# A change to a kernel

A Trainium2 kernel in raw Bass. Each change is traced through the code before it is run; then its result is given, and at the end why.

## The inputs

The reference program's inputs, by name, type and shape:

~~~text
x: float32 [4, 512, 128]
ctx_1024: float32 [4, 77, 128]
fside_SxS2_0: float32 [512, 77]
L0_xattn_Wq: float32 [128, 128]
L0_xattn_bq: float32 [128]
L0_xattn_Wk: float32 [128, 128]
L0_xattn_Wv: float32 [128, 128]
L0_xattn_Wo: float32 [128, 128]
L0_xattn_bo: float32 [128]
L0_xattn_scale_mul_log: float32 [1, 16, 1, 1]
L0_ffn_Wr: float32 [128, 8]
L0_ffn_W1: float32 [8, 128, 256]
L0_ffn_W2: float32 [8, 256, 128]
L0_ffn_W3: float32 [8, 128, 256]
L1_xattn_ln_g: float32 [128]
L1_xattn_ln_b: float32 [128]
L1_xattn_cln_g: float32 [128]
L1_xattn_cln_b: float32 [128]
L1_xattn_Wq: float32 [128, 1024]
L1_xattn_Wkv: float32 [128, 128]
L1_xattn_Wo: float32 [1024, 128]
L1_xattn_Wff1: float32 [128, 1024]
L1_xattn_Wff2: float32 [512, 128]
L1_ffn_W1: float32 [8, 128, 512]
L1_ffn_b1: float32 [8, 512]
L1_ffn_W2: float32 [8, 512, 128]
L1_ffn_b2: float32 [8, 128]
L1_ffn_Wr: float32 [128, 8]
L1_ffn_br: float32 [8]
~~~

## The kernel

This version passes the check below. Parts that the changes do not touch are left out, as marked.

~~~python
from contextlib import ExitStack
import numpy as np
import concourse.bass as bass
from concourse import mybir
F32 = mybir.dt.float32
F32R = mybir.dt.float32r
BF16 = mybir.dt.bfloat16
I32 = mybir.dt.int32
U32 = mybir.dt.uint32
ACT = mybir.ActivationFunctionType
ALU = mybir.AluOpType
AX = mybir.AxisListType.X
P = 128
EPS = 1e-5
NORM_FLOOR = 1e-24
MAX_LOG_SCALE = float(np.log(100.0))
NCONST = 4
def bass_xattn_moe_two_layers(nc, x_in, ctx_in, bias_in, Wq0, bq0, Wk0, Wv0, Wo0, bo0, scale_log,
                              Wr0, W1_0, W2_0, W3_0, ln_g, ln_b, cln_g, cln_b, Wq1, Wkv1, Wo1,
                              Wff1, Wff2, W1_1, b1_1, W2_1, b2_1, Wr1, br1, out):
    NBATCH, SEQ, D = x_in.shape
    KEYS = ctx_in.shape[1]
    H = scale_log.shape[1]
# ... lines 24 to 27 left out
    FF = Wff2.shape[0]
    T = NBATCH * SEQ
    NT = T // P
    TPB = SEQ // P
    HK = H * KEYS
    CH = -(-HK // P)
    HKP = CH * P
    G = 4
    NG = H // G
    GK = G * KEYS
    VW = HD0 + 1
    HB = 6
    BANK_AT = range(0, H, HB)
    BANK_HEADS = [min(HB, H - h) for h in BANK_AT]
    BANK_PARTS = [[(g, max(h, g * G), min(h + n, g * G + G)) for g in range(NG) if max(h, g * G) < min(h + n, g * G + G)]
                  for h, n in zip(BANK_AT, BANK_HEADS)]
    CHUNK_HEADS = [(c * P // KEYS, min(-(-(c + 1) * P // KEYS), H)) if c else (0, H) for c in range(CH)]
    ROW = D + 1
    NJ = 2 * T // P + E - 1
    REGION = T
    SLOTS = E * REGION + E * P
    NOWHERE = 1 << 20
    XB = 8
    PB = 4
    assert XB == NT // 2 and D == P and H * HD0 == P and G * 4 * HD0 == P and F0 * 2 == F1 == 512 and TPB == 4 and FF == 512
    def at(i):
        return bass.ds(i, 1)
    with ExitStack() as ctx:
        def sb(name, shape, dt=F32):
            return ctx.enter_context(nc.sbuf_tensor(name, shape, dt))
        def sem(name):
            return ctx.enter_context(nc.semaphore(name))
        x = sb("x", [P, NT, D])
        with ExitStack() as early:
            def sb_early(name, shape, dt=F32):
                return early.enter_context(nc.sbuf_tensor(name, shape, dt))
            keys0 = sb_early("keys0", [P, NBATCH, HK], F32R)
            qT_both = sb_early("qT", [P, 2, NG * P], F32R)
        qT = [qT_both[:, 0], qT_both[:, 1]]
        w2b = sb("w2b", [P, E, F1 // P, D])
        vals1 = sb("vals1", [P, NBATCH, CH, D])
# ... lines 69 to 80 left out
        prob = [pp[:, 0, :], pp[:, 1, :]]
        probT = [pp[:, 2, :], pp[:, 3, :]]
        ident = sb("ident", [P, P])
# ... lines 84 to 86 left out
        upper = sb("upper", [P, P], BF16)
        ones_b = sb("ones_b", [P, P], BF16)
        mhalf = sb("mhalf", [P, NBATCH * H])
        iota8 = sb("iota8", [P, E])
# ... lines 91 to 97 left out
        ones1 = sb("ones1", [1, E])
        zeros_b = sb("zeros_b", [1, HB * KEYS], BF16)
        empty = sb("empty", [P, 4, ROW])
        ctx_sb = sb("ctx_sb", [KEYS, NBATCH, D])
        ctxT = sb("ctxT", [P, NBATCH * KEYS])
        bias_sb = sb("bias_sb", [P, TPB, KEYS])
        wk0 = sb("wk0", [P, D])
        wv0 = sb("wv0", [P, D])
        wq0 = sb("wq0", [P, D])
# ... lines 107 to 143 left out
        def two(name, shape, dt=F32):
            t = sb(name, [shape[0], 2] + shape[1:], dt)
            return [t[:, 0], t[:, 1]]
        st0, mv0 = sb("st0", [P, NT, 6]), sb("mv0", [P, NT, 2])
        ve0, rs0 = sb("ve0", [P, NT]), sb("rs0", [P, NT])
        stA, mvA, veA, rsA, xnA = two("stA", [P, 6]), two("mvA", [P, 2]), two("veA", [P, 1]), two("rsA", [P, 1]), two("xnA", [P, D])
        stD, mvD, veD, rsD = two("stD", [P, 6]), two("mvD", [P, 2]), two("veD", [P, 1]), two("rsD", [P, 1])
        xT = two("xT", [P, P])
# ... lines 152 to 155 left out
        on, oT = two("on", [P, D]), two("oT", [P, P])
        pays = sb("pays", [P, PB, 2, ROW])
        pay = [pays[:, i] for i in range(PB)]
# ... lines 159 to 162 left out
        picks, before = two("picks", [P, E], BF16), two("before", [P, E], BF16)
# ... lines 164 to 189 left out
        ps = ctx.enter_context(nc.psum_tensor("ps", [P, 8, 512], F32))
        S = [ps[:, k, :] for k in range(3)]
        TP = [ps[:, 3, :], ps[:, 4, :]]
        MA, MC, MD = ps[:, 5, :], ps[:, 6, :], ps[:, 7, :]
        rows = [nc.dram_tensor(f"rows{l}", (SLOTS, ROW), F32, kind="Internal").ap() for l in range(2)]
        ys = [nc.dram_tensor(f"ys{l}", (2 * T, D), F32, kind="Internal").ap() for l in range(2)]
# ... lines 196 to 199 left out
        class Stage:
            def __init__(self, tag, names, again=None):
                self.s, self.base = {}, {}
                for n in names:
                    name, self.base[n] = again[n] if again and n in again else (None, 0)
                    self.s[n] = sem(f"{n}_{tag}") if name is None else name
            def __getitem__(self, n):
                return self.s[n]
            def count(self, n, v):
                return self.base[n] + v
        BOTH = ["bnA", "mvA", "veA", "rsA", "xnA", "TxA", "xT", "S", "mx", "sub", "exp", "TP0", "PT0", "TP1", "TP2",
                "PT2", "AV", "rden", "xa", "bnD", "mvD", "veD", "rsD", "xnD", "Tx2", "x2T", "route", "top", "topi",
                "oh", "picks", "bef", "rank", "rsel", "slotf", "slot"]
        ONLY0 = ["q", "qb", "qsq", "qss", "qsm", "qr", "qn", "hi", "lo", "Tq", "qT", "on", "To", "oT", "Wo", "seed", "subA", "mark", "clear"]
        ONLY1 = ["c1", "comb", "ffg", "th", "gg", "ffh", "fo", "den", "norm", "scr"]
        MOE = ["back", "Tx", "xsT", "up", "act1", "act2", "Th", "hT", "down", "y"]
        ONCE = {"margin": 1, "cnt": 1, "plan": 9, "sched": 1, "g1": 1, "gates": 3, "zero": 1}
        PRO0 = {"ctxT": 1, "ctxTs": 1, "k": 1, "ksq": 1, "kss": 1, "ksm": 1, "kr": 11, "krs": 1, "kn": 1, "khi": 1,
                "klo": 1, "kT": NBATCH, "keys0": NBATCH, "v": 1, "vT": 1, "vblk": 2, "vblko": 2, "vtp": NBATCH * CH,
                "vals0": NBATCH * 3, "ones": 1, "scl": 1, "scm": 1,
                "cbn": 1, "cmv": 1, "cve": 1, "crs": 1, "cn": 1, "cT": 1, "cTs": 1, "kv1": 2, "kT1": 1, "vT1": 1,
                "wqT": 2, "wqTs": 2, "fk": H, "keys1": H}
        PRO1 = ["fv", "foldT", "fT", "vals1", "vals1o"]
        STATS = ["bnA", "mvA", "veA", "rsA"]
        att0 = Stage("a", BOTH + ONLY0)
        again = {n: (att0[n], NT // 4 if n in STATS else NT) for n in BOTH}
        again.update({n: (att0[o], NT) for n, o in zip(ONLY1, ONLY0)})
        A = [att0, Stage("a", BOTH + ONLY1, again)]
        moe0 = Stage("m", MOE + list(ONCE))
        again = {n: (moe0[n], NJ) for n in MOE}
        again.update({n: (moe0[n], c) for n, c in ONCE.items()})
        M = [moe0, Stage("m", MOE + list(ONCE) + ["fin", "fin0"], again)]
        pro = Stage("p", PRO0)
        pro1 = Stage("p", PRO1, {n: (pro[o], PRO0[o]) for n, o in zip(PRO1, list(PRO0))})
        ld = {n: sem(f"ld_{n}") for n in ("x", "ctx", "q", "o", "moe0", "l1", "l1b", "moe1", "bias")}
        filled = [sem("filled0"), sem("filled1")]
# ... lines 236 to 241 left out
        def sent_count(l, t):
            return 32 * (l * NT // PB + t // PB + 1)
        def ring_uses(k):
            return -(-(NJ - k) // XB)
        def sentb_count(l, j):
            return 16 * (l * ring_uses(j % XB) + j // XB + 1)
        def xs_count(l, j):
            return 16 * (l * ring_uses(j % XB) + j // XB + 1)
        LAG = (8, 8)
        FILLS = SLOTS // P // 4
        S01 = ps[:, 0:2, 0:HB * KEYS].rearrange("p b (h k) -> p b h k", k=KEYS)
        S2 = ps[:, 2, 0:(H - 2 * HB) * KEYS].rearrange("p (h k) -> p h k", k=KEYS)
        AV0 = MC[:, 0:H * VW].rearrange("p (h v) -> p h v", h=H)
        RANK = MD[:, 2 * P + E:2 * P + 2 * E]
        FOLD = [S[0], S[1], S[2], TP[0]]
        def row_of(ap, n):
            return ap.rearrange("(a n) -> a n", a=1).to_broadcast([P, n])
        block = ctx.enter_context(nc.Block())
        @block.sync
        def _(sp):
# ... lines 262 to 269 left out
            sp.dma_start(wo1[:, :, :], Wo1.rearrange("(k p) d -> p k d", p=P)).then_inc(ld["l1"], 16)
            for n, v in enumerate((ln_g, ln_b, cln_g, cln_b)):
                sp.dma_start(gb[:, n:n + 1], v.rearrange("(c a) -> c a", a=1)).then_inc(ld["l1"], 16)
            sp.wait_ge(const, 1)
# ... lines 274 to 321 left out
        def _(pool):
# ... lines 323 to 328 left out
            pool.memset(upper[:, :], 1.0)
            pool.memset(ones_b[:, :], 1.0)
            pool.memset(ones_f[:, :], 1.0)
            pool.memset(before[0], 0.0)
            pool.memset(ones1[:, :], 1.0)
            pool.memset(zeros_b[:, :], 0.0)
            pool.memset(mhalf[:, :], -0.5)
            pool.memset(pp[:, :, HK:HKP], 0.0)
# ... lines 337 to 366 left out
            def values():
                pool.wait_ge(pro["vT"], pro.count("vT", 1))
                for b in range(0, NBATCH, 2):
                    if b == 2:
                        pool.wait_ge(pro["kT"], pro.count("kT", NBATCH))
                    pool.tensor_tensor(vblk[b][:, 0:HK].rearrange("p (h k) -> p h k", h=H),
                                       mask16[:, :].unsqueeze(2).to_broadcast([P, H, KEYS]),
                                       vT0[:, b * KEYS:(b + 1) * KEYS].unsqueeze(1).to_broadcast([P, H, KEYS]),
                                       ALU.mult).then_inc(pro["vblk"], 1)
            def step0(i):
                a = A[0]
                t = i - 6
                if 0 <= t < NT:
                    s = t % 2
                    pool.wait_ge(a["veD"], a.count("veD", t + 1))
                    pool.tensor_tensor(rsD[s], veD[s], mhalf[:, 0:1], ALU.pow).then_inc(a["rsD"], 1)
                if i < NT // 4:
                    pool.wait_ge(a["veA"], a.count("veA", i + 1))
                    pool.tensor_tensor(rs0[:, 4 * i:4 * i + 4], ve0[:, 4 * i:4 * i + 4], mhalf[:, 0:4], ALU.pow).then_inc(a["rsA"], 1)
                t = i - 4
                if 0 <= t < NT:
                    s = t % 2
                    pool.tensor_tensor(x[:, t, :], x[:, t, :], bo_bc[:, :], ALU.add)
                t = i - 7
                if 0 <= t < NT:
                    s = t % 2
                    if t == 0:
                        pool.wait_ge(filled[0], 16 * FILLS)
                    if t >= PB:
                        pool.wait_ge(sent[t % PB], sent_count(0, t - PB))
                    pool.tensor_copy(pay[t % PB][:, :, D:ROW].bitcast(I32), dest[:, t, :].unsqueeze(2)).then_inc(a["mark"], 1)
                    pool.wait_ge(a["mark"], a.count("mark", t + 1))
                    pool.wait_ge(a["slot"], a.count("slot", t + 1))
                    for k in range(2):
                        pool.indirect_dma_start(rows[0][:, :], bass.IndirectOffsetOnAxis(slot[t % PB][:, k:k + 1], 0), pay[t % PB][:, k, :], None,
                                                bounds_check=SLOTS - 1, oob_is_err=False).then_inc(sent[t % PB], 16)
                t = i - 1
                if 0 <= t < NT:
                    s = t % 2
                    pool.wait_ge(a["qsm"], a.count("qsm", t + 1))
                    pool.tensor_tensor(qr[s], qsm[s], mhalf[:, 0:H], ALU.pow).then_inc(a["qr"], 1)
            def step1(i):
                a = A[1]
                t = i - 5
                if 0 <= t < NT:
                    s = t % 2
                    pool.wait_ge(a["rden"], a.count("rden", t + 1))
                    pool.wait_ge(a["comb"], a.count("comb", min(t + 4, NT)))
                    p3 = prob[s][:, 0:HK].rearrange("p (h k) -> p h k", h=H)
                    pool.tensor_tensor(p3, p3, rden[s].unsqueeze(2).to_broadcast([P, H, KEYS]), ALU.mult).then_inc(a["norm"], 1)
                t = i - 8
                if 0 <= t < NT:
                    s = t % 2
                    if t == 0:
                        pool.wait_ge(filled[1], 16 * FILLS)
                    pool.wait_ge(a["slot"], a.count("slot", t + 1))
                    for k in range(2):
                        pool.indirect_dma_start(rows[1][:, :], bass.IndirectOffsetOnAxis(slot[t % PB][:, k:k + 1], 0), pay[t % PB][:, k, :], None,
                                                bounds_check=SLOTS - 1, oob_is_err=False).then_inc(sent[t % PB], 16)
                t = i - 2
                if 0 <= t < NT:
                    s = t % 2
                    pool.wait_ge(a["veA"], a.count("veA", t + 1))
                    pool.tensor_tensor(rsA[s], veA[s], mhalf[:, 0:1], ALU.pow).then_inc(a["rsA"], 1)
                t = i - 6
                if 0 <= t < NT:
                    s = t % 2
                    pool.wait_ge(a["veD"], a.count("veD", t + 1))
                    pool.tensor_tensor(rsD[s], veD[s], mhalf[:, 0:1], ALU.pow).then_inc(a["rsD"], 1)
                t = i - 2
                if 0 <= t < NT:
                    s = t % 2
                    pool.wait_ge(a["rsA"], a.count("rsA", t + 1))
                    pool.tensor_scalar(xnA[s], x[:, t, :], mvA[s][:, 0:1], rsA[s], ALU.subtract, ALU.mult).then_inc(a["xnA"], 1)
            def moe(l):
                m = M[l]
                def send(j):
                    pool.wait_ge(m["y"], m.count("y", j + 1))
                    pool.wait_ge(m["back"], m.count("back", j + 1))
                    pool.indirect_dma_start(ys[l][:, :], bass.IndirectOffsetOnAxis(back[j % XB][:, 0:1], 0),
                                            ysb[j % 2], None, bounds_check=2 * T - 1,
                                            oob_is_err=False).then_inc(sentb[j % XB], 16)
                for j in range(NJ + 3):
                    if j >= 3:
# ... lines 451 to 456 left out
            for l in range(2):
                for i in range(NT + LAG[l]):
                    step0(i) if l == 0 else step1(i)
                    if l == 0 and i == 0:
                        values()
                moe(l)
        @block.scalar
        def _(act):
# ... lines 465 to 496 left out
            def values(n0, n1):
                for n in range(n0, n1):
                    b, g = n // 3, n % 3
                    w = min(4, CH - 4 * g)
                    act.wait_ge(pro["vtp"], pro.count("vtp", b * CH + 4 * g + w))
                    act.copy(vals0[:, b, 4 * g:4 * g + w, :, 0:HD0],
                             TP[n % 2][:, 0:w * P].rearrange("p (c h d) -> p c h d", c=w, h=H)).then_inc(pro["vals0"], 1)
            def step0(i):
                a = A[0]
                t = i - 3
                if 0 <= t < NT:
                    s = t % 2
                    act.wait_ge(a["TxA"], a.count("TxA", t + 1))
                    act.copy(xT[s], MA[:, 0:P]).then_inc(a["xT"], 1)
                t = i - 8
                if 0 <= t < NT:
                    s = t % 2
                    act.wait_ge(a["To"], a.count("To", t + 1))
                    act.copy(oT[s], MC[:, 2 * P:3 * P]).then_inc(a["oT"], 1)
                t = i - 7
                if 0 <= t < NT:
                    s = t % 2
                    act.wait_ge(a["TP0"], a.count("TP0", t + 1))
                    act.copy(probT[s][:, 0:4 * P], TP[0]).then_inc(a["PT0"], 1)
                    act.wait_ge(a["TP1"], a.count("TP1", t + 1))
                    act.copy(probT[s][:, 4 * P:8 * P], TP[1])
                    act.wait_ge(a["TP2"], a.count("TP2", t + 1))
                    act.copy(probT[s][:, 8 * P:HKP], TP[0][:, 0:HKP - 8 * P]).then_inc(a["PT2"], 1)
                t = i - 3
                if 0 <= t < NT:
                    s = t % 2
                    act.wait_ge(a["qb"], a.count("qb", t + 1))
                    act.activation(qsq[s], qb[s], ACT.Square).then_inc(a["qsq"], 1)
                t = i - 5
                if 0 <= t < NT:
                    s = t % 2
                    act.wait_ge(a["Tq"], a.count("Tq", t + 1))
                    act.copy(qT[s], MA[:, :]).then_inc(a["qT"], 1)
                t = i - 5
                if 0 <= t < NT:
                    tile_bias = bias_sb[:, t % TPB, :]
                    act.wait_ge(a["clear"], a.count("clear", 2 * t + 1))
                    act.copy(S01, tile_bias.unsqueeze(1).unsqueeze(1).to_broadcast([P, 2, HB, KEYS]))
                    act.wait_ge(a["clear"], a.count("clear", 2 * t + 2))
                    act.copy(S2, tile_bias.unsqueeze(1).to_broadcast([P, H - 2 * HB, KEYS])).then_inc(a["seed"], 1)
                t = i - 6
                if 0 <= t < NT:
                    s = t % 2
                    act.wait_ge(a["sub"], a.count("sub", t + 1))
                    act.activation(prob[s][:, 0:HK], prob[s][:, 0:HK], ACT.Exp).then_inc(a["exp"], 1)
                t = i - 4
                if 0 <= t < NT:
                    s = t % 2
                    act.wait_ge(a["qn"], a.count("qn", t + 1))
                    act.copy(qsplit[s][:, :, 0, :, :].bitcast(F32R),
                             qn[s].rearrange("p (h d) -> p h d", h=H).unsqueeze(2).to_broadcast([P, H, 2, HD0])).then_inc(a["hi"], 1)
                t = i - 8
                if 0 <= t < NT:
                    s = t % 2
                    act.wait_ge(a["Tx2"], a.count("Tx2", t + 1))
                    act.copy(x2T[s], MD[:, P:2 * P]).then_inc(a["x2T"], 1)
            def step1(i):
                a = A[1]
                t = i - 7
                if 0 <= t < NT:
                    s = t % 2
                    act.wait_ge(a["TP1"], a.count("TP1", t + 1))
                    act.copy(probT[s][:, 4 * P:8 * P], TP[1])
                    act.wait_ge(a["TP0"], a.count("TP0", t + 1))
                    act.copy(probT[s][:, 0:4 * P], TP[0]).then_inc(a["PT0"], 1)
                t = i - 8
                if 0 <= t < NT:
                    s = t % 2
                    act.wait_ge(a["Tx2"], a.count("Tx2", t + 1))
                    act.copy(x2T[s], MD[:, P:2 * P]).then_inc(a["x2T"], 1)
                t = i - 4
                if 0 <= t < NT:
                    s = t % 2
                    act.wait_ge(a["TxA"], a.count("TxA", t + 1))
                    act.activation(xT[s], MA[:, 0:P], ACT.Identity, bias=gb[:, 1:2], scale=gb[:, 0:1]).then_inc(a["xT"], 1)
                t = i - 6
                if 0 <= t < NT:
                    s = t % 2
                    act.wait_ge(a["TP2"], a.count("TP2", t + 1))
                    act.copy(probT[s][:, 8 * P:HKP], TP[0][:, 0:HKP - 8 * P]).then_inc(a["PT2"], 1)
                t = i - 4
                if 0 <= t < NT:
                    s = t % 2
                    act.wait_ge(a["ffg"], a.count("ffg", t + 1))
                    act.activation(ffbuf[s], MA[:, :], ACT.Tanh, scale=0.5).then_inc(a["th"], 1)
                t = i - 5
                if 0 <= t < NT:
                    s = t % 2
                    act.wait_ge(a["sub"], a.count("sub", t + 1))
                    act.activation(prob[s][:, 0:HK], prob[s][:, 0:HK], ACT.Exp).then_inc(a["exp"], 1)
            def fold(h0, h1):
                for h in range(h0, h1):
                    act.wait_ge(pro1["fv"], pro1.count("fv", h + 1))
                    act.copy(pp[:, :, h * KEYS:(h + 1) * KEYS],
                             FOLD[h % 4][:, 0:NBATCH * KEYS].rearrange("p (b k) -> p b k", b=NBATCH)).then_inc(pro1["foldT"], 1)
# ... lines 597 to 623 left out
            for l in range(2):
                if l == 1:
                    act.wait_ge(ld["l1b"], 16 * 4)
                for i in range(NT + LAG[l]):
                    step0(i) if l == 0 else step1(i)
                    if l == 0 and i in (3, 4):
                        values(6 * (i - 3), 6 * (i - 2))
                    if l == 0 and i == NT - 1 + 7:
                        fold(0, 4)
                    if l == 0 and i == NT + 7:
                        fold(4, 8)
                act.wait_ge(M[l]["margin"], M[l].count("margin", 1))
# ... lines 636 to 649 left out
        def _(dve):
# ... lines 651 to 703 left out
            def keys_and_values():
                dve.wait_ge(const, NCONST)
                for b in range(NBATCH):
                    dve.wait_ge(pro["kT"], pro.count("kT", b + 1))
                    src = (S[2], MC, TP[0], TP[1])[b]
                    for g in range(NG):
                        ins = dve.tensor_tensor(keys0[:, b, g * GK:(g + 1) * GK].rearrange("p (h k) -> p h k", h=G),
                                          src[:, g * KEYS:(g + 1) * KEYS].unsqueeze(1).to_broadcast([P, G, KEYS]),
                                          mask4[:, :].unsqueeze(2).to_broadcast([P, G, KEYS]),
                                          ALU.mult)
                    ins.then_inc(pro["keys0"], 1)
                dve.wait_ge(pro["vT"], pro.count("vT", 1))
                for b in range(1, NBATCH, 2):
# ... lines 717 to 720 left out
            def step0(i):
# ... lines 722 to 731 left out
                    dve.tensor_scalar(xnA[s], x[:, t, :], mv0[:, t, 0:1], rs0[:, t:t + 1], ALU.subtract, ALU.mult).then_inc(a["xnA"], 1)
# ... lines 733 to 740 left out
                if 0 <= t < NT:
                    s = t % 2
                    dve.wait_ge(a["S"], a.count("S", t + 1))
                    dve.reduce_max(mx[s][:, 0:2 * HB].rearrange("p (b h) -> p b h", b=2), S01, AX)
                    dve.reduce_max(mx[s][:, 2 * HB:H], S2, AX).then_inc(a["mx"], 1)
                t = i - 2
                if 0 <= t < NT:
# ... lines 748 to 756 left out
                if 0 <= t < NT:
                    s = t % 2
                    dve.wait_ge(a["mx"], a.count("mx", t + 1))
                    dve.tensor_tensor(prob[s][:, 0:2 * HB * KEYS].rearrange("p (b h k) -> p b h k", b=2, h=HB), S01,
                                      mx[s][:, 0:2 * HB].rearrange("p (b h) -> p b h", b=2).unsqueeze(3).to_broadcast([P, 2, HB, KEYS]), ALU.subtract).then_inc(a["subA"], 1)
                    dve.tensor_tensor(prob[s][:, 2 * HB * KEYS:HK].rearrange("p (h k) -> p h k", k=KEYS), S2,
                                      mx[s][:, 2 * HB:H].unsqueeze(2).to_broadcast([P, H - 2 * HB, KEYS]), ALU.subtract).then_inc(a["sub"], 1)
                t = i - 7
                if 0 <= t < NT:
# ... lines 766 to 856 left out
            def step1(i):
# ... lines 858 to 889 left out
                if 0 <= t < NT:
                    s = t % 2
                    dve.wait_ge(a["S"], a.count("S", t + 1))
                    dve.reduce_max(mx[s][:, 0:2 * HB].rearrange("p (b h) -> p b h", b=2), S01, AX)
                    dve.reduce_max(mx[s][:, 2 * HB:H], S2, AX).then_inc(a["mx"], 1)
                t = i - 6
                if 0 <= t < NT:
# ... lines 897 to 910 left out
                if 0 <= t < NT:
                    s = t % 2
                    dve.wait_ge(a["mx"], a.count("mx", t + 1))
                    dve.tensor_tensor(prob[s][:, 0:2 * HB * KEYS].rearrange("p (b h k) -> p b h k", b=2, h=HB), S01,
                                      mx[s][:, 0:2 * HB].rearrange("p (b h) -> p b h", b=2).unsqueeze(3).to_broadcast([P, 2, HB, KEYS]), ALU.subtract)
                    dve.tensor_tensor(prob[s][:, 2 * HB * KEYS:HK].rearrange("p (h k) -> p h k", k=KEYS), S2,
                                      mx[s][:, 2 * HB:H].unsqueeze(2).to_broadcast([P, H - 2 * HB, KEYS]), ALU.subtract).then_inc(a["sub"], 1)
                t = i - 4
                if 0 <= t < NT:
# ... lines 920 to 1007 left out
                dve.wait_ge(m["plan"], m.count("plan", 6))
                dve.reduce_sum(ef[:, :], ind[:, :, :], AX)
                dve.tensor_tensor(ind2[:, :, :], ind[:, :, :], wgt[:, 0:E - 1].unsqueeze(1).to_broadcast([1, NJ, E - 1]), ALU.mult).then_inc(m["plan"], 1)
                dve.wait_ge(m["plan"], m.count("plan", 7))
                dve.reduce_sum(rf[:, :], ind2[:, :, :], AX).then_inc(m["plan"], 1)
                dve.wait_ge(m["plan"], m.count("plan", 8))
                dve.scalar_tensor_tensor(rf2[:, :], jidx[:, :], float(P), rf[:, :], ALU.mult, ALU.add).then_inc(m["plan"], 1)
                dve.wait_ge(m["plan"], m.count("plan", 9))
                dve.tensor_copy(sched[l][:, 0, :], ef[:, :])
                dve.tensor_copy(sched[l][:, 1, :], rf2[:, :]).then_inc(m["sched"], 1)
                dve.wait_ge(m["g1"], m.count("g1", 1))
                dve.tensor_scalar(gtmp[:, 1, :], gtmp[:, 0, :], 1.0, None, ALU.add).then_inc(m["gates"], 1)
                dve.wait_ge(m["gates"], m.count("gates", 1))
                dve.reciprocal(gate[:, 0, :], gtmp[:, 1, :]).then_inc(m["gates"], 1)
                dve.wait_ge(m["gates"], m.count("gates", 2))
                dve.tensor_tensor(gate[:, 1, :], gtmp[:, 0, :], gate[:, 0, :], ALU.mult).then_inc(m["gates"], 1)
            def moe(l):
                m = M[l]
                if l == 1:
                    dve.wait_ge(ld["moe1"], 64)
                    expert = [dve.value_load(sched[1][0:1, 0, at(0)], min_val=0, max_val=E - 1)]
                for j in range(NJ + 3):
                    t = j - 1
                    if 0 <= t < NJ:
                        s = t % 2
                        if l == 0:
                            dve.wait_ge(m["act1"], m.count("act1", t + 1))
                            dve.tensor_tensor(ha[s][:, 0:F0], ha[s][:, 0:F0], S[s][:, F0:2 * F0], ALU.mult).then_inc(m["act2"], 1)
                        else:
                            dve.wait_ge(m["up"], m.count("up", t + 1))
                            if t >= 2:
                                dve.wait_ge(m["Th"], m.count("Th", t - 1))
                            dve.tensor_tensor(ha[s], S[s][:, :], b1bc[:, expert[t], :], ALU.add).then_inc(m["act1"], 1)
                    t = j - 3
                    if 0 <= t < NJ:
                        s = t % 2
                        dve.wait_ge(m["down"], m.count("down", t + 1))
                        if t >= 2:
                            dve.wait_ge(sentb[(t - 2) % XB], sentb_count(l, t - 2))
                        src = (MC, MD)[s][:, 0:D]
                        if l == 0:
                            dve.tensor_copy(ysb[s], src).then_inc(m["y"], 1)
                        else:
                            dve.tensor_tensor(ysb[s], src, b2bc[:, expert[t], :], ALU.add).then_inc(m["y"], 1)
                    if l == 1 and j + 1 < NJ:
                        expert.append(dve.value_load(sched[1][0:1, 0, at(j + 1)], min_val=0, max_val=E - 1))
            for l in range(2):
                if l == 1:
                    dve.wait_ge(M[0]["gates"], M[0].count("gates", 3))
                    dve.memset(before[0], 0.0).then_inc(M[0]["zero"], 1)
                    dve.wait_ge(M[0]["zero"], M[0].count("zero", 1))
                    dve.wait_ge(ld["l1b"], 16 * 4)
                for i in range(NT + LAG[l]):
                    step0(i) if l == 0 else step1(i)
                    if l == 0 and i == 1:
                        keys_and_values()
                schedule(l)
                moe(l)
                if l == 0:
                    for n in range(1, NBATCH * 3, 2):
                        b, g = n // 3, n % 3
                        w = min(4, CH - 4 * g)
                        dve.wait_ge(pro1["fT"], pro1.count("fT", n + 1))
                        dve.tensor_copy(vals1[:, b, 4 * g:4 * g + w, :],
                                        TP[1][:, 0:w * P].rearrange("p (c d) -> p c d", c=w)).then_inc(pro1["vals1o"], 1)
            m = M[1]
            dve.wait_ge(m["gates"], m.count("gates", 3))
            for t in range(NT):
                if t % 2 == 0:
                    dve.wait_ge(xs_in[t // 2], 16 * (2 * ring_uses(t // 2) + 1))
                y0, y1 = ylast[t // 2][:, t % 2, 0, :], ylast[t // 2][:, t % 2, 1, :]
                dve.scalar_tensor_tensor(y0, y0, gate[:, 0, t:t + 1], x[:, t, :], ALU.mult, ALU.add).then_inc(m["fin0"], 1)
                dve.wait_ge(m["fin0"], m.count("fin0", t + 1))
                dve.scalar_tensor_tensor(x[:, t, :], y1, gate[:, 1, t:t + 1], y0, ALU.mult, ALU.add).then_inc(m["fin"], 1)
        @block.tensor
        def _(pe):
            mm = nc.tensor.matmul
            tr = nc.tensor.transpose
            pe.wait_ge(const, NCONST)
            pe.wait_ge(ld["ctx"], 48)
            for b in range(NBATCH):
                ins = tr(MD[:, b * KEYS:(b + 1) * KEYS], ctx_sb[:, b, :], ident[0:KEYS, 0:KEYS])
            ins.then_inc(pro["ctxT"], 1)
            pe.wait_ge(pro["ctxTs"], pro.count("ctxTs", 1))
            for b in range(NBATCH):
                ins = mm(MC[0:KEYS, b * D:(b + 1) * D], ctxT[:, b * KEYS:(b + 1) * KEYS], wk0[:, :], start=True, stop=True)
            ins.then_inc(pro["k"], 1)
            mm(MA[:, 0:NBATCH * KEYS], wv0[:, :], ctxT[:, :], start=True, stop=True).then_inc(pro["v"], 1)
            pe.wait_ge(pro["cn"], pro.count("cn", 1))
            for b in range(NBATCH):
                ins = tr(MD[:, b * KEYS:(b + 1) * KEYS], cn[:, b, :], ident[0:KEYS, 0:KEYS])
            ins.then_inc(pro["cT"], 1)
            pe.wait_ge(ld["l1"], 160)
            for g in range(2):
                for k in range(4):
                    ins = tr(S[g][:, k * P:(k + 1) * P], wq1[:, (4 * g + k) * P:(4 * g + k + 1) * P], ident[:, :])
                ins.then_inc(pro["wqT"], 1)
            pe.wait_ge(pro["cTs"], pro.count("cTs", 1))
            mm(TP[0][:, 0:NBATCH * KEYS], wkk[:, :, :].rearrange("p r d -> p (r d)"), ctxT[:, :], start=True, stop=True).then_inc(pro["kv1"], 1)
            mm(TP[1][:, 0:NBATCH * KEYS], wvv[:, :, :].rearrange("p r d -> p (r d)"), ctxT[:, :], start=True, stop=True).then_inc(pro["kv1"], 1)
            pe.wait_ge(pro["vT1"], pro.count("vT1", 1))
            pe.wait_ge(pro["klo"], pro.count("klo", 1))
            for b in range(NBATCH):
                dst = (S[2], MC, TP[0], TP[1])[b]
                for g in range(NG):
                    n = b * NG + g
                    src = k0split[:, n // 8].rearrange("k r s w d -> k (r s w d)")[:, (n % 8) * P:(n % 8 + 1) * P]
                    ins = tr(dst[:, g * KEYS:(g + 1) * KEYS], src, ident[0:KEYS, 0:KEYS])
                ins.then_inc(pro["kT"], 1)
            pe.wait_ge(pro["wqTs"], pro.count("wqTs", 2))
            for h in range(H):
                r = HD1 * (h % 2)
                if h >= 2:
                    pe.wait_ge(pro["keys1"], pro.count("keys1", h - 1))
                mm(S[h % 2][:, 0:NBATCH * KEYS], wq1T[r:r + HD1, h // 2, :], kT1[r:r + HD1, :], start=True, stop=True).then_inc(pro["fk"], 1)
            pe.wait_ge(ld["q"], 48)
            pe.wait_ge(ld["o"], 48)
            def values(n0, n1):
                if n0 == 0:
                    pe.wait_ge(pro["keys0"], pro.count("keys0", NBATCH))
                for n in range(n0, n1):
                    b, g = n // 3, n % 3
                    filled_by = "vblk" if b % 2 == 0 else "vblko"
                    pe.wait_ge(pro[filled_by], pro.count(filled_by, b // 2 + 1))
                    if n >= 2:
                        pe.wait_ge(pro["vals0"], pro.count("vals0", n - 1))
                    for c in range(4 * g, min(4 * g + 4, CH)):
                        tr(TP[n % 2][:, (c - 4 * g) * P:(c - 4 * g + 1) * P], vblk[b][:, c * P:(c + 1) * P], ident[:, :]).then_inc(pro["vtp"], 1)
            def step0(i):
                a = A[0]
                t = i - 5
                if 0 <= t < NT:
                    s = t % 2
                    pe.wait_ge(a["qT"], a.count("qT", t + 1))
                    if t >= 1:
                        pe.wait_ge(a["subA"], a.count("subA", t))
                    for bank, n in enumerate(BANK_HEADS):
                        if bank == 2 and t >= 1:
                            pe.wait_ge(a["sub"], a.count("sub", t))
                        ins = mm(S[bank][:, 0:n * KEYS], ones_b[0:1, :], zeros_b[:, 0:n * KEYS], start=True, stop=False)
                        if bank >= 1:
                            ins.then_inc(a["clear"], 1)
                    pe.wait_ge(a["seed"], a.count("seed", t + 1))
                    b = t // TPB
                    for bank, (h0, n) in enumerate(zip(BANK_AT, BANK_HEADS)):
                        for g, h, e in BANK_PARTS[bank]:
                            ins = mm(S[bank][:, (h - h0) * KEYS:(e - h0) * KEYS], qT[s][:, g * P:(g + 1) * P],
                                     keys0[:, b, h * KEYS:e * KEYS], start=False, stop=e == h0 + n)
                    ins.then_inc(a["S"], 1)
                t = i - 8
                if 0 <= t < NT:
                    s = t % 2
                    pe.wait_ge(a["xnD"], a.count("xnD", t + 1))
                    tr(MD[:, P:2 * P], pay[t % PB][:, 0, 0:D], ident[:, :]).then_inc(a["Tx2"], 1)
                t = i - 2
                if 0 <= t < NT:
                    s = t % 2
                    pe.wait_ge(a["xnA"], a.count("xnA", t + 1))
                    tr(MA[:, 0:P], xnA[s], ident[:, :]).then_inc(a["TxA"], 1)
                t = i - 7
                if 0 <= t < NT:
                    s = t % 2
                    pe.wait_ge(a["on"], a.count("on", t + 1))
                    tr(MC[:, 2 * P:3 * P], on[s], ident[:, :]).then_inc(a["To"], 1)
                t = i - 6
                if 0 <= t < NT:
                    s = t % 2
                    pe.wait_ge(a["exp"], a.count("exp", t + 1))
                    for c in range(4):
                        ins = tr(TP[0][:, c * P:(c + 1) * P], prob[s][:, c * P:(c + 1) * P], ident[:, :])
                    ins.then_inc(a["TP0"], 1)
                t = i - 2
                if 0 <= t < NT:
                    s = t % 2
                    pe.wait_ge(a["xT"], a.count("xT", t + 1))
                    mm(MA[:, P:2 * P], xT[s], wq0[:, :], start=True, stop=True).then_inc(a["q"], 1)
                t = i - 6
                if 0 <= t < NT:
                    s = t % 2
                    for c in range(4, 8):
                        ins = tr(TP[1][:, (c - 4) * P:(c - 3) * P], prob[s][:, c * P:(c + 1) * P], ident[:, :])
                    ins.then_inc(a["TP1"], 1)
                t = i - 7
                if 0 <= t < NT:
                    s = t % 2
                    pe.wait_ge(a["oT"], a.count("oT", t + 1))
                    mm(MD[:, 0:D], oT[s], wo0[:, :], start=True, stop=True).then_inc(a["Wo"], 1)
                t = i - 6
                if 0 <= t < NT:
                    s = t % 2
                    pe.wait_ge(a["PT0"], a.count("PT0", t + 1))
                    for c in range(8, CH):
                        ins = tr(TP[0][:, (c - 8) * P:(c - 7) * P], prob[s][:, c * P:(c + 1) * P], ident[:, :])
                    ins.then_inc(a["TP2"], 1)
                t = i - 4
                if 0 <= t < NT:
                    s = t % 2
                    pe.wait_ge(a["qb"], a.count("qb", min(t + 3, NT)))
                    pe.wait_ge(a["lo"], a.count("lo", t + 1))
                    halves = qsplit[s].rearrange("p h a b d -> p (h a b d)")
                    for g in range(NG):
                        ins = tr(MA[:, g * P:(g + 1) * P], halves[:, g * P:(g + 1) * P], ident[:, :])
                    ins.then_inc(a["Tq"], 1)
                t = i - 8
                if 0 <= t < NT:
                    s = t % 2
                    pe.wait_ge(a["xa"], a.count("xa", min(t + 2, NT)))
                    pe.wait_ge(a["x2T"], a.count("x2T", t + 1))
                    mm(MD[:, 2 * P:2 * P + E], x2T[s], wr[0][:, :], start=True, stop=True).then_inc(a["route"], 1)
                t = i - 6
                if 0 <= t < NT:
                    s = t % 2
                    pe.wait_ge(a["PT2"], a.count("PT2", t + 1))
                    for c, (h, e) in enumerate(CHUNK_HEADS):
                        ins = mm(MC[:, h * VW:e * VW], probT[s][:, c * P:(c + 1) * P],
                                 vals0[:, t // TPB, c, h:e, :].rearrange("p h v -> p (h v)"), start=c == 0, stop=c == CH - 1)
                    ins.then_inc(a["AV"], 1)
                t = i - 8
                if 0 <= t < NT:
                    s = t % 2
                    pe.wait_ge(a["picks"], a.count("picks", t + 1))
                    mm(RANK, upper[:, :], picks[s], start=True, stop=False)
                    mm(RANK, ones_b[:, :], before[s], start=False, stop=False)
                    mm(RANK, ones_b[0:1, :], ebase_b[0:1, :], start=False, stop=True).then_inc(a["rank"], 1)
            def step1(i):
                a = A[1]
                t = i - 8
                if 0 <= t < NT:
                    s = t % 2
                    pe.wait_ge(a["xnD"], a.count("xnD", t + 1))
                    if t >= 1:
                        pe.wait_ge(a["rsel"], a.count("rsel", t))
                    tr(MD[:, P:2 * P], pay[t % PB][:, 0, 0:D], ident[:, :]).then_inc(a["Tx2"], 1)
                t = i - 4
                if 0 <= t < NT:
                    s = t % 2
                    pe.wait_ge(a["xnA"], a.count("xnA", t + 1))
                    if t >= 2:
                        pe.wait_ge(a["fo"], a.count("fo", t - 1))
                    tr(MA[:, 0:P], xnA[s], ident[:, :]).then_inc(a["TxA"], 1)
                t = i - 6
                if 0 <= t < NT:
                    s = t % 2
                    pe.wait_ge(a["norm"], a.count("norm", t + 1))
                    for c in range(8, CH):
                        ins = tr(TP[0][:, (c - 8) * P:(c - 7) * P], prob[s][:, c * P:(c + 1) * P], ident[:, :])
                    ins.then_inc(a["TP2"], 1)
                    for c in range(4, 8):
                        ins = tr(TP[1][:, (c - 4) * P:(c - 3) * P], prob[s][:, c * P:(c + 1) * P], ident[:, :])
                    ins.then_inc(a["TP1"], 1)
                t = i - 4
                if 0 <= t < NT:
                    s = t % 2
                    pe.wait_ge(a["xT"], a.count("xT", t + 1))
                    for k in range(FF // P):
                        ins = mm(MA[:, k * P:(k + 1) * P], wff1[:, FF + k * P:FF + (k + 1) * P], xT[s], start=True, stop=True)
                    ins.then_inc(a["ffg"], 1)
                t = i - 8
                if 0 <= t < NT:
                    s = t % 2
                    pe.wait_ge(a["x2T"], a.count("x2T", t + 1))
                    mm(MD[:, 2 * P:2 * P + E], x2T[s], wr[1][:, :], start=True, stop=True).then_inc(a["route"], 1)
                t = i - 6
                if 0 <= t < NT:
                    s = t % 2
                    pe.wait_ge(a["PT2"], a.count("PT2", t + 1))
                    for c in range(4):
                        ins = tr(TP[0][:, c * P:(c + 1) * P], prob[s][:, c * P:(c + 1) * P], ident[:, :])
                    ins.then_inc(a["TP0"], 1)
                t = i - 4
                if 0 <= t < NT:
                    s = t % 2
                    if t >= 1:
                        pe.wait_ge(a["sub"], a.count("sub", t))
                    for bank, (h0, n) in enumerate(zip(BANK_AT, BANK_HEADS)):
                        ins = mm(S[bank][:, 0:n * KEYS], xT[s], keys1[:, t // TPB, h0 * KEYS:(h0 + n) * KEYS], start=True, stop=True)
                    ins.then_inc(a["S"], 1)
                t = i - 8
                if 0 <= t < NT:
                    s = t % 2
                    pe.wait_ge(a["picks"], a.count("picks", t + 1))
                    mm(RANK, upper[:, :], picks[s], start=True, stop=False)
                    mm(RANK, ones_b[:, :], before[s], start=False, stop=False)
                    mm(RANK, ones_b[0:1, :], ebase_b[0:1, :], start=False, stop=True).then_inc(a["rank"], 1)
                t = i - 5
                if 0 <= t < NT:
                    s = t % 2
                    pe.wait_ge(a["gg"], a.count("gg", min(t + 2, NT)))
                    for k in range(FF // P):
                        ins = mm(MA[:, k * P:(k + 1) * P], wff1[:, k * P:(k + 1) * P], xT[s], start=True, stop=True)
                    ins.then_inc(a["ffh"], 1)
                t = i - 6
                if 0 <= t < NT:
                    s = t % 2
                    pe.wait_ge(a["PT0"], a.count("PT0", t + 1))
                    for c in range(CH):
                        mm(MC[:, 0:D], probT[s][:, c * P:(c + 1) * P], vals1[:, t // TPB, c, :], start=c == 0, stop=False)
                    for k in range(FF // P):
                        ins = mm(MC[:, 0:D], gated[:, t % 4, k * P:(k + 1) * P], wff2[:, k, :], start=False, stop=k == FF // P - 1)
                    ins.then_inc(a["AV"], 1)
            def fold(h0, h1):
                for h in range(h0, h1):
                    r = HD1 * (h % 2)
                    if h >= 4:
                        pe.wait_ge(pro1["foldT"], pro1.count("foldT", h - 3))
                    mm(FOLD[h % 4][:, 0:NBATCH * KEYS], wo1[r:r + HD1, h // 2, :], vT1[r:r + HD1, :], start=True, stop=True).then_inc(pro1["fv"], 1)
            def moe(l):
                m = M[l]
                up = w13 if l == 0 else w1b
                w2 = w2a if l == 0 else w2b
                nk = (F0 if l == 0 else F1) // P
                if l == 0:
                    pe.wait_ge(ld["moe0"], 48)
                else:
                    pe.wait_ge(ld["moe1"], 64)
                pe.wait_ge(m["sched"], m.count("sched", 1))
                expert = [pe.value_load(sched[l][0:1, 0, at(0)], min_val=0, max_val=E - 1)]
                for j in range(NJ + 3):
                    if j < NJ:
                        pe.wait_ge(xs_in[j % XB], xs_count(l, j))
                        if j >= 1:
                            pe.wait_ge(m["xsT"], m.count("xsT", j))
                        tr(MA[:, 0:P], xs[j % XB][:, 0:D], ident[:, :]).then_inc(m["Tx"], 1)
                    t = j - 1
                    if 0 <= t < NJ:
                        s = t % 2
                        pe.wait_ge(m["xsT"], m.count("xsT", t + 1))
                        if t >= 2:
                            read = "act2" if l == 0 else "act1"
                            pe.wait_ge(m[read], m.count(read, t - 1))
                        mm(S[s][:, :], xsT[s], up[:, expert[t], :], start=True, stop=True).then_inc(m["up"], 1)
                        if t + 1 < NJ:
                            expert.append(pe.value_load(sched[l][0:1, 0, at(t + 1)], min_val=0, max_val=E - 1))
                    t = j - 3
                    if 0 <= t < NJ:
                        s = t % 2
                        pe.wait_ge(m["hT"], m.count("hT", t + 1))
                        if t >= 2:
                            pe.wait_ge(m["y"], m.count("y", t - 1))
                        for k in range(nk):
                            ins = mm((MC, MD)[s][:, 0:D], hT[s][:, k * P:(k + 1) * P], w2[:, expert[t], k, :], start=k == 0, stop=k == nk - 1)
                        ins.then_inc(m["down"], 1)
                    t = j - 2
                    if 0 <= t < NJ:
                        s = t % 2
                        pe.wait_ge(m["act2"], m.count("act2", t + 1))
                        if t >= 2:
                            pe.wait_ge(m["hT"], m.count("hT", t - 1))
                        for k in range(nk):
                            ins = tr(TP[s][:, k * P:(k + 1) * P], ha[s][:, k * P:(k + 1) * P], ident[:, :])
                        ins.then_inc(m["Th"], 1)
            for l in range(2):
                for i in range(NT + LAG[l]):
                    step0(i) if l == 0 else step1(i)
                    if l == 0 and i in (2, 3):
                        values(6 * (i - 2), 6 * (i - 1))
                    if l == 0 and i == NT - 1 + 6:
                        fold(0, 4)
                    if l == 0 and i == NT + 6:
                        fold(4, 8)
                pe.wait_ge(A[l]["rsel"], A[l].count("rsel", NT))
                pe.wait_ge(A[l]["bef"], A[l].count("bef", NT))
                mm(RANK, ones_b[:, :], before[NT % 2], start=True, stop=True).then_inc(M[l]["cnt"], 1)
                if l == 0:
                    fold(8, H)
# ... lines 1373 to 1383 left out
_INS = ['x', 'ctx_1024', 'fside_SxS2_0', 'L0_xattn_Wq', 'L0_xattn_bq', 'L0_xattn_Wk', 'L0_xattn_Wv', 'L0_xattn_Wo',
# ... lines 1385 to 1387 left out
def kernel(**inputs):
# ... lines 1389 to 1391 left out
    from concourse.bass_utils import run_bass_kernel_spmd as _run
    nc = _bacc.Bacc("TRN2", target_bir_lowering=False, num_devices=1)
    arrays, args = {}, []
    for name in _INS:
        a = _np.ascontiguousarray(inputs[name])
        arrays[f"in_{name}_dram"] = a
        args.append(nc.dram_tensor(f"in_{name}_dram", a.shape, _mybir.dt.from_np(a.dtype), kind="ExternalInput").ap())
    shape = inputs['x'].shape
    args.append(nc.dram_tensor("out_0_dram", shape, _mybir.dt.from_np(_np.dtype("float32")), kind="ExternalOutput").ap())
# ... lines 1401 to 1404 left out
~~~

## The check

Each version is built for the chip and then run in the instruction-level simulator with its race detector on. The run must end, and the outputs must be finite and agree with the reference within bounds. A version can fail by a data race, a semaphore race, a deadlock, NaN or inf, wrong values, a read of memory that it has not written, or a refusal by the build. The simulator fills memory that was never written with NaN and refuses most reads of bytes that still belong to an earlier tile.

## Change 1, to the kernel above

~~~diff
--- before.py
+++ after.py
@@ -1135,18 +1135,37 @@
                         tr(TP[n % 2][:, (c - 4 * g) * P:(c - 4 * g + 1) * P], vblk[b][:, c * P:(c + 1) * P], ident[:, :]).then_inc(pro["vtp"], 1)
             def step0(i):
                 a = A[0]
+                t = i - 8
+                if 0 <= t < NT:
+                    s = t % 2
+                    pe.wait_ge(a["xnD"], a.count("xnD", t + 1))
+                    tr(MD[:, P:2 * P], pay[t % PB][:, 0, 0:D], ident[:, :]).then_inc(a["Tx2"], 1)
+                t = i - 2
+                if 0 <= t < NT:
+                    s = t % 2
+                    pe.wait_ge(a["xnA"], a.count("xnA", t + 1))
+                    tr(MA[:, 0:P], xnA[s], ident[:, :]).then_inc(a["TxA"], 1)
+                t = i - 7
+                if 0 <= t < NT:
+                    s = t % 2
+                    pe.wait_ge(a["on"], a.count("on", t + 1))
+                    tr(MC[:, 2 * P:3 * P], on[s], ident[:, :]).then_inc(a["To"], 1)
+                t = i - 6
+                if 0 <= t < NT:
+                    s = t % 2
+                    pe.wait_ge(a["exp"], a.count("exp", t + 1))
+                    for c in range(4):
+                        ins = tr(TP[0][:, c * P:(c + 1) * P], prob[s][:, c * P:(c + 1) * P], ident[:, :])
+                    ins.then_inc(a["TP0"], 1)
+                t = i - 2
+                if 0 <= t < NT:
+                    s = t % 2
+                    pe.wait_ge(a["xT"], a.count("xT", t + 1))
+                    mm(MA[:, P:2 * P], xT[s], wq0[:, :], start=True, stop=True).then_inc(a["q"], 1)
                 t = i - 5
                 if 0 <= t < NT:
                     s = t % 2
                     pe.wait_ge(a["qT"], a.count("qT", t + 1))
-                    if t >= 1:
-                        pe.wait_ge(a["subA"], a.count("subA", t))
-                    for bank, n in enumerate(BANK_HEADS):
-                        if bank == 2 and t >= 1:
-                            pe.wait_ge(a["sub"], a.count("sub", t))
-                        ins = mm(S[bank][:, 0:n * KEYS], ones_b[0:1, :], zeros_b[:, 0:n * KEYS], start=True, stop=False)
-                        if bank >= 1:
-                            ins.then_inc(a["clear"], 1)
                     pe.wait_ge(a["seed"], a.count("seed", t + 1))
                     b = t // TPB
                     for bank, (h0, n) in enumerate(zip(BANK_AT, BANK_HEADS)):
@@ -1154,33 +1173,6 @@
                             ins = mm(S[bank][:, (h - h0) * KEYS:(e - h0) * KEYS], qT[s][:, g * P:(g + 1) * P],
                                      keys0[:, b, h * KEYS:e * KEYS], start=False, stop=e == h0 + n)
                     ins.then_inc(a["S"], 1)
-                t = i - 8
-                if 0 <= t < NT:
-                    s = t % 2
-                    pe.wait_ge(a["xnD"], a.count("xnD", t + 1))
-                    tr(MD[:, P:2 * P], pay[t % PB][:, 0, 0:D], ident[:, :]).then_inc(a["Tx2"], 1)
-                t = i - 2
-                if 0 <= t < NT:
-                    s = t % 2
-                    pe.wait_ge(a["xnA"], a.count("xnA", t + 1))
-                    tr(MA[:, 0:P], xnA[s], ident[:, :]).then_inc(a["TxA"], 1)
-                t = i - 7
-                if 0 <= t < NT:
-                    s = t % 2
-                    pe.wait_ge(a["on"], a.count("on", t + 1))
-                    tr(MC[:, 2 * P:3 * P], on[s], ident[:, :]).then_inc(a["To"], 1)
-                t = i - 6
-                if 0 <= t < NT:
-                    s = t % 2
-                    pe.wait_ge(a["exp"], a.count("exp", t + 1))
-                    for c in range(4):
-                        ins = tr(TP[0][:, c * P:(c + 1) * P], prob[s][:, c * P:(c + 1) * P], ident[:, :])
-                    ins.then_inc(a["TP0"], 1)
-                t = i - 2
-                if 0 <= t < NT:
-                    s = t % 2
-                    pe.wait_ge(a["xT"], a.count("xT", t + 1))
-                    mm(MA[:, P:2 * P], xT[s], wq0[:, :], start=True, stop=True).then_inc(a["q"], 1)
                 t = i - 6
                 if 0 <= t < NT:
                     s = t % 2
@@ -1222,6 +1214,13 @@
                         ins = mm(MC[:, h * VW:e * VW], probT[s][:, c * P:(c + 1) * P],
                                  vals0[:, t // TPB, c, h:e, :].rearrange("p h v -> p (h v)"), start=c == 0, stop=c == CH - 1)
                     ins.then_inc(a["AV"], 1)
+                t = i - 4
+                if 0 <= t < NT:
+                    if t >= 1:
+                        pe.wait_ge(a["subA"], a.count("subA", t))
+                    for bank in range(2):
+                        ins = mm(S[bank][:, 0:HB * KEYS], ones_b[0:1, :], zeros_b[:, :], start=True, stop=False)
+                    ins.then_inc(a["clear"], 1)
                 t = i - 8
                 if 0 <= t < NT:
                     s = t % 2
@@ -1229,6 +1228,12 @@
                     mm(RANK, upper[:, :], picks[s], start=True, stop=False)
                     mm(RANK, ones_b[:, :], before[s], start=False, stop=False)
                     mm(RANK, ones_b[0:1, :], ebase_b[0:1, :], start=False, stop=True).then_inc(a["rank"], 1)
+                t = i - 4
+                if 0 <= t < NT:
+                    if t >= 1:
+                        pe.wait_ge(a["sub"], a.count("sub", t))
+                    w = (H - 2 * HB) * KEYS
+                    mm(S[2][:, 0:w], ones_b[0:1, :], zeros_b[:, 0:w], start=True, stop=False).then_inc(a["clear"], 1)
             def step1(i):
                 a = A[1]
                 t = i - 8
~~~

### Trace

1. Diff, in order.
 - Hunk 1, top of PE `step0`: five blocks now lead the trip: Tx2 (`i - 8`, bank MD), TxA (`i - 2`, MA[:, 0:P]), To (`i - 7`, MC), TP0 (`i - 6`, TP[0]) and q (`i - 2`, MA[:, P:2P]). The score block (`i - 5`, S[0..2]) follows them and keeps its `qT` and `seed` waits. It loses the clears and their `subA`/`sub` waits.
 - Hunk 2: the same five blocks leave their old place after the score block.
 - Hunk 3: after AV, a new block `t = i - 4` waits `subA` at t, clears S[0] and S[1], and increments `clear` once.
 - Hunk 4: after RANK, a new block `t = i - 4` waits `sub` at t, clears S[2], and increments `clear` once.

2. Shapes of the new clears. `H * HD0 == P` and `G * 4 * HD0 == P` with G = 4 give HD0 = 8 and H = 16, so `BANK_HEADS` is [6, 6, 4]. `zeros_b[:, :]` is [1, HB*KEYS], the old slice for banks 0 and 1. `w` is 4*KEYS, the old slice for bank 2. Each matmul stays inside its own bank, and the operands are the bf16 pair used before, covered by `pe.wait_ge(const, NCONST)`. These are legal.

3. Count of `clear`. Old: one increment at bank 1, one at bank 2. New: one after banks 0 and 1, one after bank 2. Tile 0 gives 1 and 2, tile 7 gives 15 and 16, and tile 15 (NT = 16) gives 31 and 32. ACT waits `2 * t + 1` before `S01` and `2 * t + 2` before `S2`. The per-stage total is still 32, equal to two per tile. `again` maps an ONLY1 name only onto the first ten ONLY0 names, so `clear` is not reused. The counts agree.

4. Could the early clear hit scores still being read? At trip i = 9 the score block handles tile 4, then the clears are for tile 5. `subA` at 5 means tile 4's subtraction from S01 finished; the reduce of S01 precedes it through `mx`. Bank 2 waits `sub` at 5. The readers are done. ACT's seed of tile 5 follows the `clear` increments, and tile 5's scores at i = 10 wait for `seed` at 6. No other matmul enters S between them, so the written bits set by the clear stay set and `start=False` adds to the seed, as the Trainium skill's PSUM page describes. This closes.

5. First clear, i = 4, with no `subA` wait. S[2] held `kT` for b = 0, read by DVE; `values` at i = 2 waited `keys0` at NBATCH. S[0] and S[1] held `fk` products whose last `keys1` reader is in hidden lines. PE at i = 4 has waited `xT` at 3 (ACT trip 5) and `qb` at 3, so the printed loops on both possible readers are past their prologue. No fault is visible there. Last clear: tile 15 at i = 19, scores at 20. `fold(0, 4)` at i = 21 follows the `exp` wait at 16, which implies `sub` of tile 15. This holds.

6. Deadlock? The clear of tile i-4 at trip i needs `subA` of tile i-5, whose scores were issued earlier in that same trip. DVE must reach that subtraction without needing RANK of tile i-8 or anything from PE trip i+1. Before, PE stood at the top of trip i+1 for it, so trip i+1 products are excluded by the passing order, but RANK of tile i-8 was then already issued. The printed DVE order puts reduce and subtraction early in `step0`, ahead of a `t = i - 7` block; lines 766 to 856, which likely hold the routing, are left out. The `on` wait now ahead of the scores also rests on hidden DVE trip offsets. No cycle can be shown from the printed lines; this stays possible.

7. Waits that went with the moved blocks. The score block used to open the trip with `pe.wait_ge(a["qT"], a.count("qT", t + 1))`, so TxA followed it in PE order. Who reads MA then? ACT runs `act.copy(qT[s], MA[:, :])` for tile i-5 in its trip i, over all 512 columns. PE wrote that content in Tq for tile i-5 at trip i-1. So the old `qT` wait also protected MA from `tr(MA[:, 0:P], xnA[s], ...)` at trip i. Does another wait protect it now?

8. Run i = 5. In PE trip 4, `Tq` of tile 0 fills MA[:, 0:512]. After it come only the clears of tile 0, with no `subA` or `sub` wait; route, AV, TP and RANK have no tile yet. In trip 5, Tx2 has no tile (t = -3). TxA, t = 3, waits only `xnA` at 4, then writes MA[:, 0:128]. The `xT` wait in the q block and the `qT` wait in the score block both come after that write.
 ACT trip 5: `xT` of tile 2, `qsq` of tile 2, then the `Tq` wait at 1 and the copy of MA. Both the copy and the transpose become free once `Tq` of tile 0 is done; `xnA` of tile 3 is a DVE product of x, mv0 and rs0.

9. Could `xnA` carry the order? It would have to be issued on DVE after a wait on something ACT made after the `qT` copy of tile 0, such as `hi` of tile 1. The printed line `dve.tensor_scalar(xnA[s], x[:, t, :], mv0[:, t, 0:1], rs0[:, t:t + 1], ...)` names no such input, and it sits about ten lines into DVE `step0`, before the reduce. Lines 722 to 731 are left out, so a `lo` block ahead of it cannot be excluded.

10. Middle trip, i = 9. After Tq of tile 4 at trip 8, PE waits x2T of tile 0, xa, PT2 of tile 2, `subA`/`sub` of tile 3 and picks of tile 0. ACT's PT2 for tile 2 is in its trip 9 but stands before the `qT` copy of tile 4, and x2T of tile 0 is in ACT trip 8. Then come xnD of tile 1 and xnA of tile 7. None of these printed increments lies after the `qT` copy of tile 4. The same gap recurs each trip. The Trainium skill's PSUM page says a TensorE write and a ScalarE read of one bank and quadrant at once is a collision, and that ACT and PE queues are independent.

11. Other moved blocks. q now follows `xT` of tile i-2, made in ACT trip i+1, after the `qT` copy, so it is ordered. TP0 follows AV's PT2 wait of the previous trip. To in MC and Tx2 in MD depend on hidden DVE reads: `step1` guards Tx2 with `rsel`, while `step0` has only `xnD`. The dropped waits name no MD reader directly, so no firm finding arises there.

12. Weighing. The clear/seed/score protocol is sound. The exposed access is TxA into MA against ACT's full-bank `qT` copy: the wait that ordered them now stands behind the write, from i = 5 onward. Only a hidden DVE order could close it. A hidden-order deadlock ranks second. The forecast is a data race on PSUM bank MA.

Verdict before the run: it fails with a data race (chance of passing: 30 in 100).

### Result

The version failed with a data race.

~~~text
PsumBankConflict: PSUM bank conflict (core 0): PE WRITE(ps) and the earlier Activation READ(ps) both use PSUM bank 5, partitions 0-31, and nothing orders them: the earlier instruction is Activation instruction #53 and engine PE is only synchronized with Activation instructions through #52.
Prior Instruction I-2701 : ACT TensorCopy wait:S[Tq_a]>=1 out=[dt.float32r@qT_set:[[1024, 128], [1, 512]]] in=[dt.float32@ps_set+2560:[[4096, 128], [1, 512]]]  update:S[qT_a]++1
Current Instruction I-7374 :  PE Matmult wait:S[xnA_a]>=4 out=[dt.float32@ps_set+2560:[[4096, 128], [1, 128]]] in=[dt.float32@ident_set:[[128, 128], [1, 128]], dt.float32@xnA_set+128:[[256, 128], [1, 128]]] start_tensor_calc=True stop_tensor_calc=True is_transpose=True tile_size=(128, 128) tile_position=(0, 0)  update:S[TxA_a]++1
~~~

## Trying a fix

Step 8 found this. I-2701 is ACT's `qT` copy of tile 0; I-7374, waiting `xnA_a` at 4, is TxA of tile 3, in PSUM bank 5, MA. The repair needs the moved `qT` wait before that write: for TxA's tile t, count `t - 2` once `t >= 3`.

~~~diff
--- before.py
+++ after.py
@@ -1145,4 +1145,6 @@
                     s = t % 2
                     pe.wait_ge(a["xnA"], a.count("xnA", t + 1))
+                    if t >= 3:
+                        pe.wait_ge(a["qT"], a.count("qT", t - 2))
                     tr(MA[:, 0:P], xnA[s], ident[:, :]).then_inc(a["TxA"], 1)
                 t = i - 7
~~~

At trip i TxA handles tile i-2, so the wait covers the `qT` copy of tile i-5, whose Tq was issued in trip i-1. ACT's earlier waits, including PT2 and `oT`, have PE work issued before this point, and the old order had the same wait. No count changes. The remaining risk is hidden DVE order: a deadlock if it needs RANK before the `subA` that PE now awaits, or an MD conflict. Chance of passing: 77 in 100.

The patched version passed the check.

The run confirms that ordering TxA behind the `qT` copy removes the conflict and that no deadlock or MD conflict shows in the simulator; the patched version was not run on a chip. The patch cures the fault. TxA, and the blocks behind it on PE's queue, again wait for that copy, as in the passing kernel. The forecast's "ACT's earlier waits, including PT2 and `oT`" is wrong: ACT increments those two, and waits `TP2` and `To`.

## Why change 1 failed

The rule is in both the message and the Trainium skill's PSUM page: a TensorE write and a ScalarE read of one bank and quadrant must be ordered.

In the passing kernel the score block opened the trip, so its `qT` wait stood before the transpose on PE's in-order queue.

On a chip the pair also overlaps in columns 0 to 127, so the copy could take tile 3's transpose instead of q, or collide; harm is possible when timing lets them meet (not run).

The trace in hindsight. The forecast before the first run was right. Steps 7 and 8 decided it. Step 10 names the wrong page for the independence of the ACT and PE queues; its conclusion does not change. Steps 5, 6, 9 and 11 leaned on left-out lines. The message settles step 9's doubt: no hidden DVE line orders the copy before tile 3's `xnA`. The pass of the patched version settles step 5's hidden `keys1` reader, step 6 (no deadlock in that order) and step 11's doubts about MC and MD, in the simulator only.

To carry over. When a block with a semaphore wait moves later on an engine's queue, list every access that relied on that wait and now comes before it, reads as well as writes, including accesses to a PSUM bank the block itself never touches, and check whether another wait orders each.
